# Mixture-of-experts feed-forward with shared expert, gates and residual in fp32

A Trainium2 kernel in Tile, and a series of changes to it. Each change is traced through the code, then its result is given.

The kernel takes the batches four at a time and cuts each expert's F into groups of four 128-wide blocks, so that a unit is one half of the batches, one expert and one group. In a unit, gate_up forms the four diagonal gate and up products and then six pairs of off-diagonal ones with three products per pair instead of four (pair 0 of the first unit keeps four), using the coefficients CI, and down applies the transposed scheme to the hidden tiles to update the accumulators b, B, V and S. TensorE multiplies into eight PSUM banks, ScalarE applies Silu and copies, VectorE and Pool form sums and differences, and the sync queue loads weights and keeps derived forms in DRAM tiles. PE and Pool run in the order of the code inside manual_schedule, while the scheduler orders the sync queue, with semaphores derived from the tile accesses and an extra NoSync edge per transfer after unit 0. The first half's results are kept in DRAM and finished by close_rows; the second half's are turned back and stored in the last unit.

## The inputs

The reference program's inputs, by name, type and shape:

~~~text
x: float32 [8, 512, 256]
fside_Bx8_0: float32 [8, 8]
condB_sharedgateprob: float32 [8]
L0_cond_Wg: float32 [8, 256, 1024]
L0_cond_Wu: float32 [8, 256, 1024]
L0_cond_Wd: float32 [8, 1024, 256]
L0_cond_Sg: float32 [256, 1024]
L0_cond_Su: float32 [256, 1024]
L0_cond_Sd: float32 [1024, 256]
~~~

## The kernel

This version passes the check below.

~~~python
from contextlib import ExitStack
import concourse.bass as bass
import concourse.tile as tile
from concourse import mybir
from concourse.bass import ts
from concourse.masks import make_identity
from concourse._compat import with_exitstack
F32 = mybir.dt.float32
AF = mybir.ActivationFunctionType
ALU = mybir.AluOpType
PSUM = bass.MemoryType.PSUM
@with_exitstack
def kernel_body(
    ctx: ExitStack,
    tc: tile.TileContext,
    x: bass.AP,
    gates: bass.AP,
    shared_gate: bass.AP,
    Wg: bass.AP,
    Wu: bass.AP,
    Wd: bass.AP,
    Sg: bass.AP,
    Su: bass.AP,
    Sd: bass.AP,
    out: bass.AP,
):
    nc = tc.nc
    B, S, D = x.shape
    E, _, F = Wg.shape
    P = 128
    NT = S // P
    NE = E + 1
    NI = 4
    GRP = F // (NI * P)
    NH = B // NI
    CI = (0.0, 1.0, -1.0, 2.0)
    PAIRS = ((1, 0), (0, 2), (3, 0), (1, 2), (3, 1), (3, 2))
    STARRED = 3
    OWN = (0, 1, 2, 3)
    const = ctx.enter_context(tc.tile_pool(name="const", bufs=1))
    wpool = ctx.enter_context(tc.tile_pool(name="w", bufs=5))
    atpool = ctx.enter_context(tc.tile_pool(name="at", bufs=3))
    upool = ctx.enter_context(tc.tile_pool(name="u", bufs=3))
    xpool = ctx.enter_context(tc.tile_pool(name="xp", bufs=4))
    vpool = ctx.enter_context(tc.tile_pool(name="v", bufs=3))
    bpool = ctx.enter_context(tc.tile_pool(name="b", bufs=2))
    ppool = ctx.enter_context(tc.tile_pool(name="p", bufs=6))
    ddpool = ctx.enter_context(tc.tile_pool(name="dd", bufs=8))
    hpool = ctx.enter_context(tc.tile_pool(name="h", bufs=11))
    sumpool = ctx.enter_context(tc.tile_pool(name="sum", bufs=8))
    tpool = ctx.enter_context(tc.tile_pool(name="t", bufs=2))
    apool = ctx.enter_context(tc.tile_pool(name="ap", bufs=1))
    zpool = ctx.enter_context(tc.tile_pool(name="z", bufs=6))
    spool = ctx.enter_context(tc.tile_pool(name="s", bufs=4))
    dpool = ctx.enter_context(tc.tile_pool(name="d", bufs=2))
    iopool = ctx.enter_context(tc.tile_pool(name="io", bufs=2))
    dram = ctx.enter_context(
        tc.tile_pool(name="dram", bufs=1, space=bass.MemoryType.DRAM)
    )
    ps_g = ctx.enter_context(tc.tile_pool(name="ps_g", bufs=3, space=PSUM))
    ps_o = ctx.enter_context(tc.tile_pool(name="ps_o", bufs=1, space=PSUM))
    ident = const.tile([P, P], F32, name="ident")
    make_identity(nc, ident)
    gp = nc.gpsimd
    ve = nc.vector
    paced = [False]
    def transfer(to, at):
        ins = nc.sync.dma_start(to, at)
        if paced[0]:
            traced = reversed(nc.cur_bb.bb.instructions)
            product = next(i for i in traced if i.engine == mybir.EngineType.PE)
            tc.add_manual_dep(
                ins.ins, product.name,
                mybir.DependencyInfo(
                    mybir.DependencyClass.NoSync, mybir.DependencyReason.DATA
                ),
            )
    def weights(e):
        return (Wg[e], Wu[e], Wd[e]) if e < E else (Sg, Su, Sd)
    coef = const.tile([P, NE, B], F32, name="coef")
    gt = const.tile([P, B, E], F32, name="gt")
    sgt = const.tile([P, B], F32, name="sgt")
    def load_gates():
        nc.scalar.dma_start(
            gt.rearrange("p b e -> p (b e)"),
            gates.rearrange("b e -> (b e)").partition_broadcast(P),
        )
        nc.scalar.dma_start(sgt, shared_gate.partition_broadcast(P))
    def make_coef():
        rest = const.tile([P, B], F32, name="rest")
        gp.tensor_scalar(rest, sgt, -1.0, 1.0, ALU.mult, ALU.add)
        for e in range(E):
            gp.tensor_tensor(coef[:, e, :], gt[:, :, e], rest, ALU.mult)
        gp.tensor_copy(coef[:, E, :], sgt)
    scratch = {}
    back = {}
    xhub = {}
    xdram = {}
    turned = [False, False]
    po_next = [0]
    held = [False, False]
    def new_po(name, turns=False):
        k = po_next[0]
        if held[k]:
            k = 1 - k
        if not turns:
            po_next[0] = 1 - k
        return ps_o.tile([P, S], F32, tag=f"po{k}", name=name), k
    def turn(bank, blocks):
        for t, block in enumerate(blocks):
            nc.tensor.transpose(bank[:, ts(t, P)], block, ident)
    def load_rows(pool, tag, b):
        rows = []
        for c in range(2):
            if pool is not iopool:
                t = pool.tile([P, 2, D], F32, tag=tag, name=f"xin{b}_{c}")
            elif c == 0:
                both = pool.tile([P, NT, D], F32, tag=tag, name=f"xin{b}")
            if pool is iopool:
                t = both[:, 2 * c : 2 * c + 2]
            transfer(
                t, x[b].rearrange("(p t) d -> p t d", t=NT)[:, 2 * c : 2 * c + 2, :]
            )
            rows.append(t)
        return rows
    def squares(a, b, q):
        return a[b].rearrange("s (k q d) -> q s k d", k=2, d=32)[q]
    def load_turned(to, b):
        at = x[b].rearrange("(c r t) d -> r t c d", r=32, t=NT)
        for k in (1, 0):
            for q in range(4):
                transfer(
                    to[k][ts(q, 32)].rearrange("r (t c d) -> r t c d", t=NT, d=32),
                    at[:, :, :, ts(4 * k + q, 32)],
                )
    def first_products(u, rows):
        xt = xhub[0, 0] = xpool.tile([P, 2, S], F32, tag="x", name="x0_0")
        banks = []
        for k in range(2):
            pt, n = new_po(f"ptx0_0_{k}")
            turned[n] = True
            banks.append(pt)
        for m in range(2):
            u.bank[0, 0, m] = new_bank(u, m, "c00")
        def half(t, c):
            return t.rearrange("d (l t h) -> d l t h", l=4, h=32)[:, :, 2 * c : 2 * c + 2]
        def bring(c, k):
            at = banks[k].rearrange("d (l t h) -> d t h l", l=4, h=32)
            for t in range(2):
                nc.tensor.transpose(at[:, 2 * c + t], rows[c][:, t, ts(k, P)], ident)
            (nc.scalar.copy if k else ve.tensor_copy)(half(xt[:, k], c), half(banks[k], c))
        def product(c, m):
            nc.tensor.matmul(
                half(u.bank[0, 0, m], c), u.raw[0][:, m, 0], half(xt[:, 0], c),
                start=c == 0, stop=True, skip_group_check=True,
            )
        bring(0, 0)
        bring(0, 1)
        product(0, 0)
        bring(1, 0)
        product(0, 1)
        bring(1, 1)
        product(1, 0)
        product(1, 1)
    def turn_x(h, rows):
        for i in range(1, NI):
            xt = xpool.tile([P, 2, S], F32, tag="x", name=f"x{h}_{i}")
            for n_, k in enumerate((1, 0)):
                pt, n = new_po(f"ptx{h}_{i}_{k}")
                at = pt.rearrange("d (l t h) -> d t h l", l=4, h=32)
                for t in range(NT):
                    nc.tensor.transpose(at[:, t], rows[i][t // 2][:, t % 2, ts(k, P)], ident)
                turned[n] = True
                if k == 1:
                    nc.scalar.copy(xt[:, 1], pt)
                else:
                    ve.scalar_tensor_tensor(
                        xt[:, 0], xt[:, 1], -CI[i], pt, ALU.mult, ALU.add
                    )
                if n_ == 1:
                    xhub[h, i] = xt
                yield
    def prepare(h):
        def tile_of(name):
            return iopool.tile([P, 2, S], F32, tag="io", name=f"{name}{h}")
        for i in range(NI):
            to = xdram[h, i] = dram.tile([P, 2, S], F32, tag=f"xd{h}_{i}", name=f"xd{h}_{i}")
            rows = [
                zpool.tile([P, S], F32, tag="z", name=f"xin{i}_{k}_{h}") for k in range(2)
            ]
            load_turned(rows, NI * h + i)
            yield
            yield
            both = tile_of(f"xt{i}_")
            for k in (1, 0):
                ve.transpose(both[:, k], rows[k])
                if k == 0 and CI[i] != 0.0:
                    ve.scalar_tensor_tensor(
                        both[:, 0], both[:, 1], -CI[i], both[:, 0], ALU.mult, ALU.add
                    )
                yield
            yield
            for k in (1, 0):
                transfer(to[:, k], both[:, k])
            yield
        for p, (i, j) in enumerate(PAIRS):
            d = CI[i] - CI[j]
            to = dram.tile([P, 3, S], F32, tag=f"xs{h}_{p}", name=f"xs{h}_{p}")
            at = {}
            for n in (i, j):
                at[n] = tile_of(f"f{p}_{n}_")
                transfer(at[n], xdram[h, n])
            yield
            yield
            v, B_i, B_j = at[i][:, 0], at[i][:, 1], at[j][:, 1]
            gp.tensor_tensor(v, v, at[j][:, 0], ALU.subtract)
            if d != 1.0:
                gp.tensor_scalar(v, v, 1.0 / d, 0.0, ALU.mult, ALU.add)
            yield
            gp.tensor_tensor(B_j, v, B_j, ALU.add)
            yield
            gp.tensor_tensor(B_i, v, B_i, ALU.add)
            yield
            yield
            yield
            for k, made in enumerate((v, B_j, B_i)):
                transfer(to[:, k], made)
            scratch[h, p] = to
            yield
    def load_x(h, i):
        xhub[h, i] = xpool.tile([P, 2, S], F32, tag="x", name=f"x{h}_{i}")
        transfer(xhub[h, i], xdram[h, i])
    def x_difference(u, p):
        i, j = PAIRS[p]
        v = vpool.tile([P, S], F32, tag="v", name=f"v{u.name}_{p}")
        if (u.h, p) not in scratch:
            d = CI[i] - CI[j]
            ve.tensor_sub(v, xhub[u.h, i][:, 0], xhub[u.h, j][:, 0])
            if d != 1.0:
                nc.scalar.mul(v, v, 1.0 / d)
        else:
            transfer(v, scratch[u.h, p][:, 0])
        u.V[p] = v
    def x_sums(u, p):
        i, j = PAIRS[p]
        v = u.V[p]
        b = bpool.tile([P, 2, S], F32, tag="b", name=f"b{u.name}_{p}")
        if (u.h, p) not in scratch:
            ve.tensor_add(b[:, 0], v, xhub[u.h, j][:, 1])
            gp.tensor_tensor(b[:, 1], v, xhub[u.h, i][:, 1], ALU.add)
            scratch[u.h, p] = dram.tile(
                [P, 3, S], F32, tag=f"xs{u.h}_{p}", name=f"xs{u.h}_{p}"
            )
            u.store.append((scratch[u.h, p], v, b))
        else:
            transfer(b, scratch[u.h, p][:, 1:3])
        u.VB[p] = b
    def store_forms(u):
        for to, v, b in u.store:
            transfer(to[:, 0], v)
            transfer(to[:, 1:3], b)
        u.store = []
    def touch_banks():
        banks = [
            pool.tile([P, S], F32, tag=tag, name=f"touch{tag}{k}")
            for pool, tag, n in ((ps_g, "g0", 3), (ps_g, "g1", 3), (ps_o, "po0", 1), (ps_o, "po1", 1))
            for k in range(n)
        ]
        zero = zpool.tile([P, 2 * S], mybir.dt.bfloat16, tag="z", name="zero")[:, :S]
        ve.memset(zero, 0.0)
        warm = const.tile([P, 1], F32, name="warm")
        nc.scalar.activation(warm, ident[:, 0:1], AF.Silu)
        for bank in banks:
            nc.tensor.matmul(bank, zero[:, 0:P], zero, start=True, stop=True)
    class Unit:
        pass
    units = []
    for h in range(NH):
        for e in range(NE):
            for g in range(GRP):
                u = Unit()
                u.n, u.h, u.e, u.g = len(units), h, e, g
                u.opens = e == 0 and g == 0
                u.closes = e == NE - 1 and g == GRP - 1
                u.name = f"{h}_{e}_{g}"
                u.raw, u.at, u.U, u.W, u.V, u.VB = {}, {}, {}, {}, {}, {}
                u.Ps, u.Ds, u.f, u.bank, u.h_ = {}, {}, {}, {}, {}
                u.sg, u.rows, u.cols, u.X, u.store = {}, {}, {}, {}, []
                u.sums = []
                u.ad, u.Ud, u.Wd = {}, {}, {}
                units.append(u)
    def load_w(u, i, queue=transfer):
        if i not in u.raw:
            u.raw[i] = wpool.tile([P, 2, 2, P], F32, tag="w", name=f"w{u.name}_{i}")
        t = u.raw[i]
        known = (u.e, u.g, "at", i) in forms
        for m in range(2):
            block = weights(u.e)[m][:, ts(NI * u.g + i, P)]
            if known:
                queue(t[:, m, 0], block[0:P])
            else:
                queue(t[:, m], block.rearrange("(k p) f -> p k f", p=P))
        if known:
            queue(t[:, :, 1], forms[u.e, u.g, "at", i])
    forms = {}
    def keep_form(u, name, p, tile_):
        if u.h:
            return
        at = dram.tile(
            list(tile_.shape), F32, tag=f"f{name}{u.name}{p}", name=f"f{name}{u.name}_{p}"
        )
        forms[u.e, u.g, name, p] = at
        lag = 10 if name in ("ad", "Ud") else 4
        made.append((clock[0] + lag, at, tile_))
        made.sort(key=lambda m: m[0])
    made = []
    clock = [0]
    def store_made():
        clock[0] += 1
        while made and made[0][0] <= clock[0]:
            _, to, tile_ = made.pop(0)
            transfer(to, tile_)
    def known_form(u, name, p, tile_):
        if u.h == 0 or (u.e, u.g, name, p) not in forms:
            return False
        transfer(tile_, forms[u.e, u.g, name, p])
        return True
    def make_at(u, i):
        raw = u.raw[i]
        if CI[i] == 0.0 or u.h:
            u.at[i] = raw[:, :, 1]
            return
        t = atpool.tile([P, 2, P], F32, tag="at", name=f"at{u.name}_{i}")
        at_of(t, CI[i], raw[:, :, 0], raw[:, :, 1])
        u.at[i] = t
        keep_form(u, "at", i, t)
    def at_of(t, c, a, A):
        if c == -1.0:
            gp.tensor_tensor(t, A, a, ALU.subtract)
        else:
            gp.tensor_tensor(t, a, A, ALU.add)
            if c == 2.0:
                gp.tensor_tensor(t, t, a, ALU.add)
    def w_difference(u, p):
        i, j = PAIRS[p]
        U = upool.tile([P, 2, P], F32, tag="u", name=f"u{u.name}_{p}")
        u.U[p] = U
        if not known_form(u, "U", p, U):
            gp.tensor_tensor(U, u.at[i], u.at[j], ALU.subtract)
            keep_form(u, "U", p, U)
    def w_sums(u, p):
        i, j = PAIRS[p]
        d = CI[i] - CI[j]
        W = bpool.tile([P, 2, 2, P], F32, tag="wb", name=f"wb{u.name}_{p}")
        u.W[p] = W
        if known_form(u, "W", p, W):
            return
        a = [u.raw[k][:, :, 0] for k in (i, j)]
        if d != 1.0:
            for r in range(2):
                nc.scalar.mul(W[:, r], a[r], d)
                a[r] = W[:, r]
        gp.tensor_tensor(W[:, 0], u.U[p], a[0], ALU.subtract)
        gp.tensor_tensor(W[:, 1], a[1], u.U[p], ALU.subtract)
        keep_form(u, "W", p, W)
    def load_d(u):
        t = dpool.tile([P, NI, D], F32, tag="wd", name=f"wd{u.name}")
        r0 = NI * u.g * P
        transfer(
            t, weights(u.e)[2][r0 : r0 + NI * P].rearrange("(c p) d -> p c d", p=P)
        )
        u.raw_d = t
    def make_ad(u):
        a, A = u.raw_d[:, :, 0:P], u.raw_d[:, :, P : 2 * P]
        t = dpool.tile([P, NI - 1, P], F32, tag="ad", name=f"ad{u.name}")
        known = known_form(u, "ad", 0, t)
        for i in range(NI):
            u.ad[i] = A[:, i]
            if CI[i] != 0.0:
                u.ad[i] = t[:, i - 1]
                if not known:
                    at_of(u.ad[i], CI[i], a[:, i], A[:, i])
        if known:
            return
        keep_form(u, "ad", 0, t)
        u.a2 = dpool.tile([P, NI, P], F32, tag="a2", name=f"a2{u.name}", bufs=1)
        gp.tensor_scalar(u.a2, a, 2.0, 0.0, ALU.mult, ALU.add)
    def d_forms(u, p):
        i, j = PAIRS[p]
        lo, hi = min(i, j), max(i, j)
        made = upool.tile([P, 3, P], F32, tag="ud", name=f"ud{u.name}_{p}", bufs=6)
        U, W = made[:, 0], made[:, 1:3]
        u.Ud[p] = U
        u.Wd[p] = {lo: W[:, 0], hi: W[:, 1]}
        if known_form(u, "Ud", p, made):
            return
        gp.tensor_tensor(U, u.ad[i], u.ad[j], ALU.subtract)
        at, d = U.unsqueeze(1).to_broadcast([P, 2, P]), CI[i] - CI[j]
        for c, a in ((2.0, u.a2), (1.0, u.raw_d)):
            if d >= c:
                gp.tensor_tensor(W, at, a[:, lo : hi + 1 : hi - lo, 0:P], ALU.subtract)
                at, d = W, d - c
        keep_form(u, "Ud", p, made)
    def new_bank(u, m, name, spare=False):
        if spare and u.n == 0:
            turned[m] = False
            return ps_o.tile([P, S], F32, tag=f"po{m}", name=f"{name}{m}_{u.name}")
        return ps_g.tile([P, S], F32, tag=f"g{m}", name=f"{name}{m}_{u.name}")
    def finish(u, m, i, j, bank):
        if m == 0:
            s = spool.tile([P, S], F32, tag="sg", name=f"sg{i}{j}_{u.name}")
            nc.scalar.activation(s, bank, AF.Silu)
            u.sg[i, j] = s
        else:
            b = NI * u.h + j
            t = hpool.tile([P, S], F32, tag="h", name=f"h{i}{j}_{u.name}")
            ve.scalar_tensor_tensor(
                t, u.sg[i, j], coef[:, u.e, b : b + 1], bank, ALU.mult, ALU.mult
            )
            u.h_[i, j] = t
    def P_step(u, i, m):
        if (i, i, m) not in u.bank:
            bank = u.bank[i, i, m] = new_bank(u, m, f"c{i}{i}", i == 3)
            nc.tensor.matmul(
                bank, u.raw[i][:, m, 0], xhub[u.h, i][:, 0], start=True, stop=True
            )
        bank = u.bank[i, i, m]
        if i < 3:
            t = ppool.tile([P, S], F32, tag="p", name=f"P{i}{m}_{u.name}")
            nc.scalar.copy(t, bank)
            u.Ps[i, m] = t
        for p, (k, j) in enumerate(PAIRS):
            if max(k, j) == i and not plain(u, p):
                o = u.Ps[min(k, j), m]
                t = o
                if i < 3:
                    t = zpool.tile([P, S], F32, tag="z", name=f"f{k}{j}{m}_{u.name}")
                if k == i:
                    ve.tensor_sub(t, o, bank)
                else:
                    ve.tensor_sub(t, bank, o)
                u.f[p, m] = t
    def Q_step(u, i, m):
        bank = u.bank[i, i, m]
        nc.tensor.matmul(
            bank, u.at[i][:, m], xhub[u.h, i][:, 1],
            start=False, stop=True, skip_group_check=True,
        )
        t = ddpool.tile([P, S], F32, tag="dd", name=f"D{i}{m}_{u.name}")
        u.Ds[i, m] = t
        if u.n == 0 and m == 1:
            nc.scalar.copy(t, bank)
        finish(u, m, i, i, bank)
        if u.n or m == 0:
            nc.scalar.copy(t, bank)
    def seed(u, p):
        if plain(u, p):
            return
        i, j = PAIRS[p]
        for m in range(2):
            u.bank[j, i, m] = new_bank(u, m, f"c{j}{i}")
            nc.scalar.copy(u.bank[j, i, m], u.f[p, m])
    def plain(u, p):
        return u.n == 0 and p == 0
    def plain_weights(u, p):
        u.T = {}
        for i, j in (PAIRS[p], PAIRS[p][::-1]):
            a, A = u.raw[i][:, :, 0], u.raw[i][:, :, 1]
            u.T[i, j] = A
            if CI[j] != 0.0:
                u.T[i, j] = upool.tile([P, 2, P], F32, tag="u", name=f"t{u.name}_{i}{j}")
                at_of(u.T[i, j], CI[j], a, A)
    def plain_step(u, i, j, m, last):
        if (i, j, m) not in u.bank:
            u.bank[i, j, m] = new_bank(u, m, f"c{i}{j}")
        bank = u.bank[i, j, m]
        nc.tensor.matmul(
            bank,
            u.T[i, j][:, m] if last else u.raw[i][:, m, 0],
            xhub[u.h, j][:, 1 if last else 0],
            start=not last, stop=True, skip_group_check=last,
        )
        if last:
            finish(u, m, i, j, bank)
    def R1_step(u, p, m):
        i, j = PAIRS[p]
        if plain(u, p):
            plain_step(u, j, i, m, False)
            return
        bank = u.bank[j, i, m]
        nc.tensor.matmul(
            bank, u.U[p][:, m], u.V[p], start=False, stop=True, skip_group_check=True
        )
        other = new_bank(u, m, f"c{i}{j}")
        u.bank[i, j, m] = other
        ve.tensor_sub(other, u.Ds[j, m], bank)
    def R_step(u, p, m, r):
        i, j = PAIRS[p] if r == 0 else PAIRS[p][::-1]
        bank = u.bank[i, j, m]
        nc.tensor.matmul(
            bank, u.W[p][:, r, m], u.VB[p][:, r],
            start=False, stop=True, skip_group_check=True,
        )
        if r == 1:
            ve.tensor_add(bank, bank, u.Ds[j, m])
        finish(u, m, i, j, bank)
    def h_sums(u, p):
        i, j = PAIRS[p]
        if not starred(u, p):
            return
        u.X[p] = tpool.tile([P, S], F32, tag="t", name=f"X{p}_{u.name}")
        ve.tensor_sub(u.X[p], u.h_[j, i], u.h_[i, j])
        for k, l in ((i, j), (j, i)):
            for which, n in (("rows", k), ("cols", l)):
                u.sums.append((which, n, (k, l)))
    def add_sum(u):
        which, n, at = u.sums.pop(0)
        sums = getattr(u, which)
        first = n not in sums
        if first:
            sums[n] = sumpool.tile([P, S], F32, tag="sum", name=f"{which}{n}_{u.name}")
        gp.tensor_tensor(sums[n], u.h_[n, n] if first else sums[n], u.h_[at], ALU.add)
    def flush_sums(u, which, n):
        while any(w == which and k == n for w, k, _ in u.sums):
            add_sum(u)
    def starred(u, p):
        return u.n + 1 < len(units) or p < STARRED
    def closes(u, p):
        return ending(u) and starred(u, p) or u.n + 2 == len(units) and p >= STARRED
    def ending(u):
        return u.closes and u.h + 1 == NH
    kept = {}
    def keep(u, acc, *keys):
        for key in keys:
            if key in acc:
                kept[key] = dram.tile(
                    [P, S], F32, tag=f"kept{key[0]}{key[1]}", name=f"kept{key[0]}{key[1]}"
                )
                transfer(kept[key], acc[key])
    def down(u, acc):
        opened = u.closes and u.h + 1 < NH
        def tile_of(key):
            acc[key] = apool.tile(
                [P, S], F32, tag=f"acc{key[0]}{key[1]}", name=f"acc{key[0]}{key[1]}_{u.h}"
            )
            return acc[key]
        def put(key, bank, s):
            if key not in acc:
                if s == 1.0:
                    nc.scalar.copy(tile_of(key), bank)
                else:
                    nc.scalar.mul(tile_of(key), bank, s)
            elif s == 1.0:
                ve.tensor_add(acc[key], bank, acc[key])
            elif s == -1.0:
                ve.tensor_sub(acc[key], acc[key], bank)
            else:
                ve.scalar_tensor_tensor(acc[key], bank, s, acc[key], ALU.mult, ALU.add)
        def seeded(key, w, b):
            po, k = new_po(f"{key[0]}{key[1]}_{u.name}")
            full = key in acc and not turned[k]
            turned[k] = False
            if full:
                nc.scalar.copy(po, acc[key])
            nc.tensor.matmul(
                po, w, b, start=not full, stop=True, skip_group_check=full
            )
            return po, full
        def carried(key, w, b):
            po, full = seeded(key, w, b)
            if full:
                nc.scalar.copy(acc[key], po)
            else:
                put(key, po, 1.0)
            return po if full else acc[key]
        def single(key, w, b):
            po, k = new_po(f"{key[0]}{key[1]}_{u.name}")
            turned[k] = False
            nc.tensor.matmul(po, w, b, start=True, stop=True)
            return po, k
        late = []
        def close_late():
            while late:
                p, i, j, d = late.pop(0)
                V = acc["V", p]
                if d == 1.0:
                    gp.tensor_tensor(acc["b", i], acc["b", i], V, ALU.add)
                    gp.tensor_tensor(acc["b", j], acc["b", j], V, ALU.subtract)
                else:
                    put(("b", i), V, 1.0 / d)
                    put(("b", j), V, -1.0 / d)
        def pair(p):
            i, j = PAIRS[p]
            d = CI[i] - CI[j]
            A, k = single(("r", p), u.Wd[p][i], u.h_[i, j])
            put(("B", j), A, 1.0)
            held[k] = True
            close_late()
            yield
            args = u.Wd[p][j], u.h_[j, i]
            if p in OWN and not closes(u, p):
                carried(("S", p), *args)
            else:
                if p in OWN:
                    o, full = seeded(("S", p), *args)
                    if not full:
                        ve.tensor_add(o, o, acc["S", p])
                else:
                    o, _ = single(("s", p), *args)
                put(("B", i), o, -1.0)
                put(("V", p), o, -1.0)
            yield
            nc.tensor.matmul(
                A, u.Ud[p], u.X[p], start=False, stop=True, skip_group_check=True
            )
            put(("V", p), A, 1.0)
            if closes(u, p):
                late.append((p, i, j, d))
            held[k] = False
            po_next[0] = 1 - k
            if opened:
                keep(u, acc, ("V", p), ("S", p))
            yield
        if u.n + 1 < len(units):
            order = (0, 1, 2, 3, 4, "p0", "q0", 5, "q1", "p1", "q2", "p2", "q3", "p3")
        else:
            order = (0, 1, 2, "q1", "q2", "p1", "q0", "p2", "q3", "p0", "p3")
        done = {}
        for what in order:
            if isinstance(what, int):
                yield from pair(what)
                continue
            close_late()
            i = int(what[1])
            if what[0] == "p":
                flush_sums(u, "rows", i)
                done[what] = carried(("b", i), u.raw_d[:, i, 0:P], u.rows[i])
            else:
                flush_sums(u, "cols", i)
                po, _ = single(("q", i), u.ad[i], u.cols[i])
                put(("B", i), po, 1.0)
                done[what] = po
            if opened:
                keep(u, acc, ("b" if what[0] == "p" else "B", i))
            if ending(u) and f"p{i}" in done and f"q{i}" in done:
                if CI[i] != 0.0:
                    put(("B", i), done[f"p{i}"], -CI[i])
                for r in (0, 1):
                    ends[u.h, i, r] = acc["bB"[r], i]
            yield
    def load_back(h, i):
        if (h, i) not in back:
            xr = iopool.tile([P, S // 32, 2, 32], F32, tag="io", name=f"xr{h}_{i}")
            for q in range(4):
                transfer(xr[ts(q, 32)], squares(x, NI * h + i, q))
            back[h, i] = xr
        return back[h, i]
    def turn_back(h, i, r):
        b = NI * h + i
        block = ends.pop((h, i, r))
        pt, n = new_po(f"pto{b}_{r}")
        turned[n] = True
        turn(pt, [block[:, ts(t, P)] for t in range(NT)])
        pt = pt.rearrange("p (t d) -> p t d", t=NT)
        for c, xr in enumerate(last_rows[i]):
            part = xr[:, :, ts(r, P)]
            ve.tensor_add(part, pt[:, 2 * c : 2 * c + 2], part)
    def close_rows(h):
        def pair_of(name):
            return iopool.tile([P, 2, S], F32, tag="io", name=f"{name}_{h}")
        for i in range(NI):
            y = pair_of(f"y{i}")
            for r in range(2):
                transfer(y[:, r], kept["bB"[r], i])
            yield
            for p, (k, j) in enumerate(PAIRS):
                if i not in (k, j):
                    continue
                s = (1.0 if i == k else -1.0) / (CI[k] - CI[j])
                vs = pair_of(f"vs{i}_{p}")
                transfer(vs[:, 0], kept["V", p])
                if p in OWN:
                    transfer(vs[:, 1], kept["S", p])
                yield
                yield
                if p in OWN:
                    ve.tensor_sub(vs[:, 0], vs[:, 0], vs[:, 1])
                    if i == k:
                        ve.tensor_sub(y[:, 1], y[:, 1], vs[:, 1])
                    yield
                ve.scalar_tensor_tensor(y[:, 0], vs[:, 0], s, y[:, 0], ALU.mult, ALU.add)
                yield
            if CI[i] != 0.0:
                ve.scalar_tensor_tensor(
                    y[:, 1], y[:, 0], -CI[i], y[:, 1], ALU.mult, ALU.add
                )
            xr = load_back(h, i)
            yield
            yield
            for r in range(2):
                t = zpool.tile([P, S], F32, tag="z", name=f"to{i}_{r}_{h}")
                ve.transpose(t, y[:, r])
                ve.tensor_add(
                    xr[:, :, r], t.rearrange("p (c d) -> p c d", d=32), xr[:, :, r]
                )
                yield
            for q in range(4):
                transfer(squares(out, NI * h + i, q), xr[ts(q, 32)])
            yield
    last_rows = {}
    tails = {}
    def tail_banks(j, pools):
        tails[j] = [
            pool.tile([P, 2, D], F32, tag=tag, name=f"tail{j}_{c}")
            for c, (pool, tag) in enumerate(pools)
        ]
    def tail(u, i, j, first):
        for t in range(NT):
            bank = tails[j][t // 2][:, t % 2]
            nc.tensor.matmul(
                bank, u.h_[i, j][:, ts(t, P)], u.raw_d[:, i],
                start=first and t % 2 == 0, stop=True, skip_group_check=True,
            )
    def store_rows(j):
        b = NI * (NH - 1) + j
        for c, xr in enumerate(last_rows[j]):
            for t in (0, 1) if j == NI - 1 and c == 1 else (slice(0, 2),):
                if j in tails:
                    ve.tensor_add(xr[:, t], tails[j][c][:, t], xr[:, t])
                at = out[b].rearrange("(p c t) d -> p c t d", c=2, t=2)[:, c]
                transfer(at[:, t], xr[:, t])
    HUB_STEPS = [
        (what[0], int(what[1]), int(what[2]))
        for what in "Q00 Q01 P10 P11 P20 P21 Q10 Q11 Q20 Q21 P30 P31 R00 Q30 R01 Q31".split()
    ]
    def gate_up(u, nxt):
        def differences(p):
            x_difference(u, p)
            w_difference(u, p)
        def sums(p):
            x_sums(u, p)
            w_sums(u, p)
        if plain(u, 0):
            plain_weights(u, 0)
        for p, make in ((0, w_difference), (0, w_sums), (1, w_difference), (1, w_sums)):
            if not plain(u, p):
                make(u, p)
        if u.n:
            make_at(u, 3)
        w_difference(u, 2)
        ahead = ((0, x_difference), (0, x_sums), (1, x_difference), (1, x_sums), (2, x_difference))
        if u.n:
            for p, make in ahead:
                make(u, p)
        step = 0
        for kind, i, m in HUB_STEPS:
            if (kind, i, m) == ("P", 3, 0) and u.n or (kind, i, m) == ("Q", 1, 0) and u.n == 0:
                seed(u, 0)
            if (kind, i, m) == ("P", 3, 0) and u.n == 0:
                seed(u, 1)
            if kind == "Q":
                Q_step(u, i, m)
            elif kind == "P":
                P_step(u, i, m)
                if u.n == 0 and m == 1 and i in (1, 3):
                    for p, make in ahead[:2] if i == 1 else ahead[2:]:
                        if not plain(u, p):
                            make(u, p)
            else:
                R1_step(u, 0, m)
            step += 1
            store_made()
            if step == 2 and u.n:
                make_ad(u)
            if step in (3, 5, 7, 9, 11, 13) and u.n:
                d_forms(u, (step - 3) // 2)
            yield
        if u.n == 0:
            make_ad(u)
            for p in range(len(PAIRS)):
                d_forms(u, p)
        for p in range(len(PAIRS)):
            last = p + 1 == len(PAIRS)
            if p + 3 < len(PAIRS):
                differences(p + 3)
            if nxt is not None:
                if p >= 2:
                    load_w(nxt, p - 2)
                    if p < 5:
                        make_at(nxt, p - 2)
            store_forms(u)
            if p == 5 and nxt is not None:
                load_d(nxt)
            if not last and u.n:
                seed(u, p + 1)
            for m in range(2):
                if not last:
                    R1_step(u, p + 1, m)
                elif nxt is not None:
                    P_step(nxt, 0, m)
                yield
                for r in range(2):
                    if plain(u, p):
                        i, j = PAIRS[p]
                        if r == 0:
                            plain_step(u, j, i, m, True)
                        else:
                            plain_step(u, i, j, m, False)
                            yield
                            plain_step(u, i, j, m, True)
                    else:
                        R_step(u, p, m, r)
                    store_made()
                    if m == 1 and r == 1:
                        h_sums(u, p)
                        if u.n == 0 and p + 2 < len(PAIRS):
                            seed(u, p + 2)
                        if p + 2 < len(PAIRS):
                            sums(p + 2)
                    yield
    HUB = "GGD" * 8
    BLOCK = "GGDGGDGGD"
    ORDER = HUB + BLOCK * 6
    FIRST = "TGGTGGTGG" + "G" * 18 + BLOCK * 5
    LAST = (
        HUB + BLOCK * 4 + "GDGDGDGDGDGD" + "GDGDBGBXGBBGBBGBB" + "SXXXXXSSS"
    )
    ENDS = [(1, 0), (1, 1), (2, 0), (2, 1), (0, 0), (0, 1), (3, 0), (3, 1)]
    TAILS = [
        (1, 3, ((ps_g, "g0"), (ps_g, "g1"))),
        (1, 2, ((ps_g, "g0"), (ps_g, "g0"))),
        (2, 1, ((ps_o, "po0"), (ps_o, "po1"))),
        (3, 1, None),
        (3, 2, None),
        (2, 3, None),
    ]
    STORES = [0, 1, 2, 3]
    TAKE = 22
    ends = {}
    AHEAD_AT = (8, 11, 14, 17, 20)
    CLOSE_AT = (5, 8, 11, 14, 17, 20, 23)
    HAND = {mybir.EngineType.PE, mybir.EngineType.Pool}
    by_hand = ExitStack()
    by_hand.enter_context(
        tc.manual_schedule(engines=HAND | {mybir.EngineType.Activation})
    )
    load_w(units[0], 0, nc.scalar.dma_start)
    load_gates()
    touch_banks()
    loaded = []
    for i in range(NI):
        loaded.append(load_rows(hpool, "h", i))
        if i:
            load_w(units[0], i)
    turning = turn_x(0, loaded)
    first_products(units[0], loaded[0])
    for m in range(2):
        P_step(units[0], 0, m)
    load_d(units[0])
    make_coef()
    for i in range(NI):
        make_at(units[0], i)
    behind, acc, ahead, closing = iter(()), {}, prepare(1), close_rows(0)
    for u in units:
        final = u.closes
        nxt = units[u.n + 1] if u.n + 1 < len(units) else None
        g = gate_up(u, nxt)
        nG = nD = 0
        for what in FIRST if u.n == 0 else LAST if nxt is None else ORDER:
            if what == "G":
                if nG == TAKE:
                    for _ in behind:
                        pass
                    if u.opens:
                        acc = {}
                    behind = down(u, acc)
                if final and nxt is not None and nG in (18, 21, 24, 27):
                    load_x(u.h + 1, (nG - 18) // 3)
                if nxt is None and nG == 40:
                    for i in range(NI):
                        last_rows[i] = load_rows(
                            *((zpool, "z") if i < 3 else (iopool, "io")), NI * u.h + i
                        )
                if nG > TAKE and nG % 2 == 0 or nxt is None:
                    for _ in range(2 if nxt is None else 1):
                        if u.sums:
                            add_sum(u)
                for _ in range(2 if u.n and units[u.n - 1].opens else 1):
                    if nG < TAKE and u.n and units[u.n - 1].sums:
                        add_sum(units[u.n - 1])
                next(g)
                nG += 1
            elif what == "T":
                for _ in range(2):
                    next(turning, None)
            elif what == "B":
                turn_back(u.h, *ENDS.pop(0))
            elif what == "X":
                i, j, pools = TAILS.pop(0)
                if pools:
                    tail_banks(j, pools)
                tail(u, i, j, bool(pools))
            elif what == "S":
                store_rows(STORES.pop(0))
            else:
                next(behind, None)
                nD += 1
                if u.n >= 2 and nD in AHEAD_AT:
                    next(ahead, None)
                if u.h and u.n % (NE * GRP) >= 2 and nD in CLOSE_AT and nxt is not None:
                    next(closing, None)
        for _ in g:
            pass
        if u.closes:
            for _ in ahead:
                pass
        if u.n + 2 == len(units):
            for _ in closing:
                pass
        if u.n == 0:
            paced[0] = True
            by_hand.close()
            by_hand.enter_context(tc.manual_schedule(engines=HAND))
        for _ in turning:
            pass
    by_hand.close()
_INS = [
    "x",
    "fside_Bx8_0",
    "condB_sharedgateprob",
    "L0_cond_Wg",
    "L0_cond_Wu",
    "L0_cond_Wd",
    "L0_cond_Sg",
    "L0_cond_Su",
    "L0_cond_Sd",
]
_OUTS = [((8, 512, 256), "float32")]
def kernel(**inputs):
    import numpy as _np
    import concourse.bacc as _bacc
    import concourse.tile as _tile
    from concourse import mybir as _mybir
    from concourse.bass_utils import run_bass_kernel_spmd as _run
    nc = _bacc.Bacc("TRN2", target_bir_lowering=False, num_devices=1)
    arrays, args = {}, []
    for name in _INS:
        a = _np.ascontiguousarray(inputs[name])
        arrays[f"in_{name}_dram"] = a
        args.append(nc.dram_tensor(f"in_{name}_dram", a.shape, _mybir.dt.from_np(a.dtype), kind="ExternalInput").ap())
    for i, (shape, dtype) in enumerate(_OUTS):
        dt = _mybir.dt.from_np(_np.dtype(dtype))
        args.append(nc.dram_tensor(f"out_{i}_dram", shape, dt, kind="ExternalOutput").ap())
    with _tile.TileContext(nc) as tc:
        kernel_body(tc, *args)
    r = _run(nc, [arrays], core_ids=[0])
    got = tuple(r.results[0][f"out_{i}_dram"] for i in range(len(_OUTS)))
    return got[0]
~~~

## The check

Each version is built for the chip and then run in the instruction-level simulator with its race detector on. The run must end, and the outputs must be finite and agree with the reference within bounds. A version can fail by a data race (a PSUM bank conflict among them), a semaphore race, a deadlock, NaN or inf, wrong values, a read of memory that it has not written, or a refusal by the build. The simulator fills memory that was never written with NaN and refuses most reads of bytes that still belong to an earlier tile. Tile gives a tile its slot at its first write; tiles of one tag take their slots in the order in which the code first writes them, while other ready work may be reordered; a deadlock over slots is found when the kernel is built.

## Change 1, to the kernel above

~~~diff
--- before.py
+++ after.py
@@ -607,7 +607,7 @@
                         ve.tensor_add(o, o, acc["S", p])
                 else:
                     o, _ = single(("s", p), *args)
-                put(("B", i), o, -1.0)
+                put(("B", i), o, -d)
                 put(("V", p), o, -1.0)
             yield
             nc.tensor.matmul(
@@ -676,7 +676,7 @@
             for p, (k, j) in enumerate(PAIRS):
                 if i not in (k, j):
                     continue
-                s = (1.0 if i == k else -1.0) / (CI[k] - CI[j])
+                s, d = 1.0 if i == k else -1.0, CI[k] - CI[j]
                 vs = pair_of(f"vs{i}_{p}")
                 transfer(vs[:, 0], kept["V", p])
                 if p in OWN:
~~~

The change scales the update of acc["B", i] in pair by -d where it was -1.0, and makes s in close_rows a bare sign, with the coefficient difference bound to d. Two things are to be checked: whether the product in o needs the factor d at put(("B", i), o, -d), and whether the kept V and S values that close_rows adds into y carry the scale that s assumes.

`d_forms` sets U = ad_i - ad_j and subtracts d whole multiples of a. For pair 5, `(3, 2)`, d is 3, so both `u.a2` and `u.raw_d` are subtracted. Since ad_j = A_j + CI[j]·a_j, the product in `o` is (ad_i - A_j - CI[i]·a_j)·h[j, i]. The cols product adds ad_i·h[j, i] to `acc["B", i]`, so one subtraction of `o` leaves the wanted (A_j + CI[i]·a_j)·h[j, i]. `put(("B", i), o, -d)` subtracts pair 5's `o` three times in every unit but the last, whose `order` leaves pair 5 out, so `acc["B", 3]`, from which the second column half of batch 3 is formed, is wrong before `close_rows` reads it. Pairs 2 and 3, with d = 2, go wrong where `closes(u, p)` holds.

The V updates use 1.0 and -1.0 on products of undivided `Ud` and `Wd`. Once S is subtracted, V sums to d·(a_j·h[j, i] - a_i·h[i, j]). S itself is rightly used at scale one. The b accumulator needs V over d, yet `s` is a bare sign and `d` is never used. This second fault comes later, doubles or triples the V term in `y[:, 0]` for the pairs with d of 2 or 3 and, where `CI[i]` is not 0, reaches `y[:, 1]` through `-CI[i]`.

Verdict: it gives wrong values.

Result: the version gave wrong values.

~~~text
output 0 (8, 512, 256): relative error 5.503e-01 (under 2e-2 is asked for); farthest at (3, 373, 135): 9.799816131591797 for 1.9486522674560547
~~~

## Change 2, to the kernel above

~~~diff
--- before.py
+++ after.py
@@ -224,12 +224,12 @@
             yield
             yield
             for k, made in enumerate((v, B_j, B_i)):
-                transfer(to[:, k], made)
+                nc.sync.dma_start(to[:, k], made)
             scratch[h, p] = to
             yield
     def load_x(h, i):
         xhub[h, i] = xpool.tile([P, 2, S], F32, tag="x", name=f"x{h}_{i}")
-        transfer(xhub[h, i], xdram[h, i])
+        nc.sync.dma_start(xhub[h, i], xdram[h, i])
     def x_difference(u, p):
         i, j = PAIRS[p]
         v = vpool.tile([P, S], F32, tag="v", name=f"v{u.name}_{p}")
@@ -239,7 +239,7 @@
             if d != 1.0:
                 nc.scalar.mul(v, v, 1.0 / d)
         else:
-            transfer(v, scratch[u.h, p][:, 0])
+            nc.sync.dma_start(v, scratch[u.h, p][:, 0])
         u.V[p] = v
     def x_sums(u, p):
         i, j = PAIRS[p]
@@ -253,12 +253,12 @@
             )
             u.store.append((scratch[u.h, p], v, b))
         else:
-            transfer(b, scratch[u.h, p][:, 1:3])
+            nc.sync.dma_start(b, scratch[u.h, p][:, 1:3])
         u.VB[p] = b
     def store_forms(u):
         for to, v, b in u.store:
-            transfer(to[:, 0], v)
-            transfer(to[:, 1:3], b)
+            nc.sync.dma_start(to[:, 0], v)
+            nc.sync.dma_start(to[:, 1:3], b)
         u.store = []
     def touch_banks():
         banks = [
~~~

The change issues loads and stores of the x forms in prepare, load_x, x_difference, x_sums and store_forms with nc.sync.dma_start directly, without the NoSync edge that transfer adds. Two things are to be checked: whether loads into the slots of tags x, v and b can wait for a slot without blocking a transfer that frees it, and whether reads of scratch and xdram follow the stores that fill them.

`transfer` itself calls `nc.sync.dma_start(to, at)`, and the edge it adds is `DependencyClass.NoSync`, so no semaphore wait is lost. Tag x has 4 slots, and `load_x` starts at nG = 18, after the 16 hub steps that last read `xhub[0, i]`. Tag b has 2: pair p + 2 takes pair p's slot at the end of pair p, after its `R_step` calls and its store. Tag v has 3. In unit 1 `differences(3)` loads into the slot of pair 0's v, whose store stands below it in `store_forms(u)`. That store needs only a finished v and a free DRAM tile, and SP is not in `HAND`, so it can be placed ahead of the load.

Each `scratch` and `xdram` tile has its own DRAM tag, and none is overwritten by another. Unit 0 stores pairs 1 to 5 by p = 4 and unit 1 stores pair 0 at p = 0; later units read them. `ahead` is drained before the second half reads `scratch[1, p]`. The diff moves no call, and the read-after-write wait comes from each DRAM tile's access history.

Verdict: it passes the check.

Result: the version passed the check.

## Change 3, to the kernel above

~~~diff
--- before.py
+++ after.py
@@ -784,10 +784,10 @@
             if p + 3 < len(PAIRS):
                 differences(p + 3)
             if nxt is not None:
-                if p >= 2:
-                    load_w(nxt, p - 2)
-                    if p < 5:
-                        make_at(nxt, p - 2)
+                if 1 <= p < 5:
+                    load_w(nxt, p - 1)
+                if 2 <= p < 5:
+                    make_at(nxt, p - 2)
             store_forms(u)
             if p == 5 and nxt is not None:
                 load_d(nxt)
~~~

The change issues each load_w(nxt, ...) one pair earlier in gate_up, at p from 1 to 4, and leaves make_at(nxt, p - 2) where it was. Two things are to be checked: whether every reader of the u.raw tile whose w slot a load takes is written before that load, and whether the sync queue can wait there without holding back a transfer that those readers need.

Tag w has 5 slots and a unit uses 4, so tile i of `nxt` needs i of the four `u.raw` tiles released, and tile 0 needs all of the preceding unit's released or, in unit 0, takes the free fifth. Hub steps and `plain_step` finish with raw by the end of pair 0. `w_difference(u, 5)` stands above the load at p = 2. `w_sums` of pair p + 2 closes pair p. The last one reading `raw[0]` is pair 2's, written in pair 0, against the load at p = 2. For `raw[1]` it is pair 4's, in pair 2, against p = 3. For `raw[2]` and `raw[3]` it is pair 5's, in pair 3, against p = 4 and the next unit's p = 1.

Those readers need slots of U (3) and W (2), which are not released before the stores of `keep_form`. With a lag of 4 and four `store_made` calls per pair, U of pair p is stored in pair p - 3 and W in pair p - 1, or in the hub when made ahead of it, before reuse. The `known_form` loads they use also stand above the `load_w` call. The load's NoSync edge names a product already traced, so no circle closes.

Verdict: it passes the check.

Result: the version passed the check.
